# A change to a kernel

A Trainium2 kernel in raw Bass. Each change is traced through the code before it is run; then its result is given, and at the end why.

## The inputs

From the reference program:

~~~python
kernel_name = 'mk_decoder_postln_d1_seqx_r4_5c2a32'
~~~

The reference program's inputs, by name, type and shape:

~~~text
x: float32 [16, 112, 256]
ctx_2048: float32 [16, 375, 512]
mask_BxS2_if0: int32 [16, 375]
L0_attn_W_in: float32 [1024, 256]
L0_attn_conv_w: float32 [512, 4]
L0_attn_conv_b: float32 [512]
L0_attn_log_dt: float32 [512]
L0_attn_log_A_real: float32 [512, 8]
L0_attn_A_imag: float32 [512, 8]
L0_attn_C_re: float32 [512, 8]
L0_attn_C_im: float32 [512, 8]
L0_attn_D: float32 [512]
L0_attn_W_out: float32 [256, 512]
L0_xattn_W_in: float32 [256, 256]
L0_xattn_b_in: float32 [256]
L0_xattn_g_res: float32 [256]
L0_xattn_g_init: float32 [512]
L0_ffn_Wr: float32 [8, 256]
L0_ffn_br: float32 [8]
L0_ffn_W1: float32 [8, 1024, 256]
L0_ffn_b1: float32 [8, 1024]
L0_ffn_W2: float32 [8, 256, 1024]
L0_ffn_b2: float32 [8, 256]
~~~

## The kernel

This version passes the check below. Parts that the changes do not touch are left out, as marked.

~~~python
from contextlib import ExitStack
import math
import numpy as np
import concourse.bass as bass
from concourse import mybir
F32 = mybir.dt.float32
BF16 = mybir.dt.bfloat16
I32 = mybir.dt.int32
ALU = mybir.AluOpType
ACT = mybir.ActivationFunctionType
AX_X = mybir.AxisListType.X
NB, L, D = 16, 112, 256
H, MODES, TAPS = 512, 8, 4
C, PATCHES = 512, 375
NE, FF = 8, 1024
T = NB * L
P = 128
HT = H // P
DT = D // P
FT = FF // P
NC = 4
CB = NB // NC
CW = CB * L
NFFT = 2 * L
PT, PP = 3, 125
LO, LA = 16, L // 16
TILES = (T - NE) // P + NE
TPE = -(-T // P)
EPS = 1e-5
LOGP = -0.001
DECAY = -math.log(-math.expm1(LOGP))
BCOEF = math.exp(LOGP)
MAGIC = 1.5 * 2.0 ** 23
TWO_PI_HI = 6.28125
TWO_PI_LO = 2 * math.pi - TWO_PI_HI
PI_BELOW = 3.1415925
PAST = 1.0e4
def constant_columns():
    t = np.arange(L)
    parts = {}
    def put(name, a):
        full = np.zeros((P, a.shape[1]), np.float32)
        full[:a.shape[0]] = a
        parts[name] = full
    put("ident", np.eye(P))
    put("iota", np.tile(np.arange(P), (P, 1)))
    put("part", np.arange(P)[:, None])
    lags = list(LO * np.arange(LA)) + list(range(LO)) + [0.5]
    put("lags", np.tile(np.array(lags), (P, 1)))
# ... lines 50 to 70 left out
    put("seq_m16", np.tile(np.arange(NB) - NB, (P, 1)))
    put("expert_m8", np.tile(np.arange(NE) - NE, (P, NB)))
    not_first = np.ones((NE, NB))
    not_first[:, 0] = 0
    put("seq_reset", np.tile(not_first.ravel(), (P, 1)))
    put("tile_from", np.tile(P * np.arange(TPE), (P, NE)))
    put("tile_no", np.tile(np.arange(TILES).repeat(NE), (P, 1)))
# ... lines 78 to 82 left out
def need(engine, semaphore, value):
    if not (isinstance(value, int) and value <= 0):
        engine.wait_ge(semaphore, value)
def decoder_layer(nc, ins, out):
    at, _ = constant_columns()
    n_const = max(b for _, b in at.values())
    NLAG = LA + LO + 1
    with ExitStack() as ctx:
        def sb(name, shape, dt=F32):
            return ctx.enter_context(nc.sbuf_tensor(name, shape, dt))
        def sem(name):
            return ctx.enter_context(nc.semaphore(name))
        x2_rows = nc.dram_tensor("x2_rows", (T + 1, D), F32, kind="Internal").ap()
        ps = ctx.enter_context(nc.psum_tensor("ps", [P, 8, 512], F32))
        class Region:
            def __init__(self, tensor, words):
                self.tensor, self.words, self.used = tensor, words, 0
            def cut(self, words, rows=P):
                self.used += words
                assert self.used <= self.words, (self.used, self.words)
                return self.tensor[0:rows, self.used - words:self.used]
        consts = sb("consts", [P, n_const])
        n_early = at["eps"][1]
        def const(name, rows=P):
            a, b = at[name]
            return consts[0:rows, a:b]
        ident = const("ident")
        ones16 = sb("ones16", [P, P], BF16)
        tri16 = sb("tri16", [L, L], BF16)
        w_x = sb("w_x", [P, DT, D])
# ... lines 113 to 117 left out
        logits = sb("logits", [L, NB * NE])
        w1_flat = sb("w1", [P, NE * DT * FF])
        w1 = w1_flat[:, :].rearrange("p (e k f) -> p e k f", e=NE, k=DT)
        r = Region(w1_flat, NE * DT * FF)
        nm = HT * NLAG * MODES
        theta = r.cut(2 * nm)
        turns = r.cut(2 * nm)
        mag = r.cut(nm)
        n_prod = LA * LO * 2 * MODES
        k_prods = [w1_flat[:, 0:n_prod], w1_flat[:, n_prod:2 * n_prod], r.cut(n_prod)]
        assert 2 * n_prod <= 5 * nm
        k_tmp = r.cut(HT * LA * MODES).rearrange("p (h a m) -> p h a m", h=HT, a=LA)
        modes_a = r.cut(HT * LA * 2 * MODES).rearrange("p (h a m) -> p h a m", h=HT, a=LA)
        modes_c = r.cut(HT * LO * 2 * MODES).rearrange("p (h c m) -> p h c m", h=HT, c=LO)
        cplx = r.cut(HT * LA * MODES * 2).rearrange("p (s h a m) -> p s h a m", s=2, h=HT, a=LA)
        kern = r.cut(HT * L).rearrange("p (h l) -> p h l", h=HT)
        kern_t = r.cut(H, L)
        log_dt, dt, d_skip = r.cut(HT), r.cut(HT), r.cut(HT)
        ssm = r.cut(4 * HT * MODES).rearrange("p (s m) -> p s m", s=4)
        km = r.cut(24 * HT * MODES).rearrange("p (s m) -> p s m", s=24)
        conv_w = r.cut(HT * TAPS).rearrange("p (h w) -> p h w", h=HT)
        conv_b = r.cut(HT)
        conv_acc = r.cut(2 * CW).rearrange("p (r n) -> p r n", r=2)
        conv_x = r.cut(2 * CW).rearrange("p (r n) -> p r n", r=2)
        lens = r.cut(PATCHES, NB).bitcast(I32)
        ends = r.cut(4 * PATCHES, NB).rearrange("b (s n) -> b s n", s=4)
        ends_t = r.cut(PT * NB, PP)
        far = k_prods[2][0:PP, 0:T]
        pad_row = r.cut(D, 1)
        assert r.used >= 3 * DT * FF
        k_prods.append(r.cut(n_prod))
        fall = k_prods[3][0:L, 0:T]
        dt_count, recip_count, mag_count = [], [], []
        w2_flat = sb("w2", [P, NE * FT * D])
        w2 = w2_flat[:, :].rearrange("p (e m d) -> p e m d", e=NE, m=FT)
        r = Region(w2_flat, NE * FT * D)
        x_time = r.cut(NB * H, L).rearrange("p (b h) -> p b h", b=NB)
        hid_t = r.cut(DT * T).rearrange("p (k t) -> p k t", k=DT)
        w_in = r.cut(DT * 2 * H).rearrange("p (k h) -> p k h", k=DT)
        w_out = r.cut(HT * D).rearrange("p (k d) -> p k d", k=HT)
        spec = r.cut(3 * H, L).rearrange("p (s h) -> p s h", s=3)
        shared = sb("shared", [P, 2048])
        plug = shared[0:L, 0:T]
        decay = shared[0:L + 1, 0:T]
        b2 = shared[:, :].rearrange("p (e d) -> p e d", e=NE)
        N_B = 10176
        stage_b = sb("stage_b", [P, N_B])
        r = Region(stage_b, N_B)
        def two(words, rows=P):
            return r.cut(2 * words, rows).rearrange("p (r n) -> p r n", r=2)
        prod = r.cut(4 * H, L).rearrange("p (s h) -> p s h", s=4)
        y_spec = r.cut(2 * H, L).rearrange("p (s h) -> p s h", s=2)
        z_act, gated = two(HT * L), two(HT * L)
        x_res, x1, x2_sum, x2, ctx_sb = two(D, L), two(D, L), two(D, L), two(D, L), two(C, L)
        late = r.used
        x1_pre = r.cut(D, L)
        x1_t, x2_t = two(DT * L), two(DT * L)
        u = two(D, L + 1)
        decay_b = two(L, L + 1)
        ctx_sq = r.cut(C // 2, L).bitcast(BF16)
        small_b = r.cut(80, L)
        bn = [small_b[:, 0:6], small_b[:, 6:12]]
        mv = [[small_b[:, 12 + 4 * n + 2 * q:14 + 4 * n + 2 * q] for q in range(2)] for n in range(2)]
        nr = [[small_b[:, 20 + 8 * n + 4 * q:24 + 8 * n + 4 * q] for q in range(2)] for n in range(2)]
        cs = [small_b[:, 36 + 4 * q:40 + 4 * q] for q in range(2)]
        rr = [small_b[:, 44 + 4 * q:48 + 4 * q] for q in range(2)]
        r = Region(stage_b, N_B)
        run = stage_b[0:L, late:late + T]
        hits = r.cut(PT * T // 2, PP).bitcast(BF16).rearrange("p (k n) -> p k n", k=PT)
        assert r.used <= 6 * H + 4 * HT * L
        r = Region(stage_b, N_B)
        h_sb = r.cut(FF)
        h_t = two(FF)
        rows_t = two(D)
        y_sum, y_row = two(D), two(D)
        rows = r.cut(4 * D).rearrange("p (r n) -> p r n", r=4)
        rt = r.cut(9 * NB * NE).rearrange("p (s n) -> p s n", s=9)
        one_hot = r.cut(NB * NE // 2, L).bitcast(BF16)
        tile_n = r.cut(NE * TPE)
        per_e = r.cut(4 * NE).rearrange("p (s e) -> p s e", s=4)
        tile_hits = r.cut(TILES * NE)
        tile_e = r.cut(2 * (TILES + 1)).rearrange("p (s n) -> p s n", s=2)
        tile_expert = r.cut(TILES + 1).bitcast(I32)
        slot_f = r.cut(NB, L)
        slot_part, slot_tile = r.cut(NB, L), r.cut(NB, L)
        in_place = r.cut(NB * P // 2, L).bitcast(BF16).rearrange("p (b n) -> p b n", b=NB)
        in_tile = r.cut(NB * TILES, L).rearrange("p (b i) -> p b i", b=NB)
        token_parts = r.cut(NB * TILES, L).bitcast(BF16).rearrange("p (b s i) -> p b s i", b=NB, s=2)
        token_of = r.cut(TILES).bitcast(I32)
        token_f = r.cut(TILES)
        f_bn, f_mv, f_nr = r.cut(6), two(2), two(2)
        f_index = two(1).bitcast(I32)
        g_index = r.cut(4).bitcast(I32).rearrange("p (r n) -> p r n", r=4)
        loaded = {k: sem("loaded_" + k) for k in (
            "consts_early", "consts", "ssm", "w_in_x", "w_in_z", "conv", "w_out", "lens", "small", "b2", "w1", "w2", "pad")}
        hid_loaded = [sem(f"hid_loaded{c}") for c in range(NC)]
        far_set = sem("far_set")
        ones_set, tri_set = sem("ones_set"), sem("tri_set")
        b_step, ends_ps, ends_sb, hits_set, count_ps = (
            sem(s) for s in ("b_step", "ends_ps", "ends_sb", "hits_set", "count_ps"))
        run_set, plug_set, plug_scan, plug_ready, fall_step, decay_set, decay_kept = (
            sem(s) for s in ("run_set", "plug_set", "plug_scan", "plug_ready", "fall_step", "decay_set",
                             "decay_kept"))
        k_exp, k_pool, k_phase, k_recip, k_sin, k_prod_set, k_sum = (
            sem(s) for s in ("k_exp", "k_pool", "k_phase", "k_recip", "k_sin", "k_prod_set", "k_sum"))
        kern_ps, kern_sb, spec_ps, spec_set = (sem(s) for s in ("kern_ps", "kern_sb", "spec_ps", "spec_set"))
        in_ps, acc_set, tap_set, conv_done, act_x, xt_ps, xt_set = (
            sem(s) for s in ("in_ps", "acc_set", "tap_set", "conv_done", "act_x", "xt_ps", "xt_set"))
# ... lines 226 to 250 left out
        PRO, EPI = 6, 4
        F_PRO, F_UNROLL = 4, 4
        F_AHEAD = 3
        def b_steps(engine, step):
            for s in range(PRO):
                step(s // 2, s % 2)
            with engine.Fori(PRO // 2, NB // 2) as pair:
                for q in range(2):
                    step(pair, q)
            for s in range(NB, NB + EPI):
                step(s // 2, s % 2)
        def seq(pair, q, lag):
            par, half = (q - lag) % 2, pair + (q - lag) // 2
            b = 2 * half + par
            if isinstance(b, int) and not 0 <= b < NB:
                return None, par, half
            return b, par, half
        def f_steps(engine, step, finish=None):
# ... lines 269 to 271 left out
            with engine.Fori(1, 1 + groups) as group:
                for q in range(F_UNROLL):
                    step(group, q)
            used = engine.value_load(tile_expert[0:1, TILES:TILES + 1], min_val=TPE, max_val=TILES)
            def last_steps(s):
                def end(tiles):
                    for n in range(s, tiles + 2):
                        step(n // F_UNROLL, n % F_UNROLL, tiles)
                    if finish:
                        finish(tiles)
                if s == TILES:
                    end(TILES)
                    return
                with engine.If(used > s):
                    step(s // F_UNROLL, s % F_UNROLL)
                    last_steps(s + 1)
# ... lines 288 to 290 left out
        def tile_of(group, q, lag, tiles):
            place, g = (q - lag) % F_UNROLL, group + (q - lag) // F_UNROLL
            i = F_UNROLL * g + place
            if isinstance(i, int) and not 0 <= i < tiles:
                return None, place, g
            return i, place, g
        def apart(engine, *waits):
            waits = [(s, v if isinstance(v, int) else engine.snap(v)) for s, v in waits]
            if not all(isinstance(v, int) for _, v in waits):
                engine.wait_ge(loaded["consts"], 16)
            for s, v in waits:
                need(engine, s, v)
        K_PHASE = 7
        block = ctx.enter_context(nc.Block())
        @block.sync
        def _(sp):
            sp.dma_start(lens, ins["lens"]).then_inc(loaded["lens"], 16)
            sp.dma_start(consts[:, 0:n_early], ins["consts"][:, 0:n_early]).then_inc(loaded["consts_early"], 16)
            sp.dma_start(w_in[:, :, 0:H], ins["w_in"][:, :, 0:H]).then_inc(loaded["w_in_x"], 16)
            def load_hid(c):
                sp.dma_start(hid_t[:, :, c * CW:(c + 1) * CW], ins["x_t"][:, :, c * CW:(c + 1) * CW])\
                  .then_inc(hid_loaded[c], 16)
            load_hid(0)
            for dst, name in ((conv_w, "conv_w"), (conv_b, "conv_b"), (d_skip, "d_skip")):
                sp.dma_start(dst, ins[name]).then_inc(loaded["conv"], 16)
            for c in range(1, NC):
                load_hid(c)
            sp.dma_start(consts[:, n_early:], ins["consts"][:, n_early:]).then_inc(loaded["consts"], 16)
# ... lines 319 to 330 left out
            def step(pair, q):
                b, par, half = seq(pair, q, 4)
                if b is not None:
                    sp.wait_ge(x2_set, b + 1)
                    sp.dma_start(x2_rows[bass.ds(b * L, L), :], x2[:, par, :]).then_inc(x2_stored[par], 16)
                b, par, half = seq(pair, q, 1)
                if b is not None:
                    sp.wait_ge(dft_ps, b + 1)
                    sp.dma_start(w2_flat[:, bass.ds(b * H, H)], w2_pieces[:, bass.ds(b * H, H)])\
                      .then_inc(loaded["w2"], 16)
                b, par, half = seq(pair, q, 0)
                if b is None:
                    return
                need(sp, u_set, b - 1)
                sp.dma_start(ctx_sb[:, par, :], ins["ctx"][b, :, :]).then_inc(c_loaded[par], 16)
                need(sp, pre_set, b - 1)
                sp.dma_start(x_res[:, par, :], ins["x"][b, :, :]).then_inc(x_loaded[par], 16)
                if isinstance(b, int) and b == 0:
                    sp.wait_ge(spec_set, HT)
                    sp.wait_ge(xt_ps, HT * NC)
                    sp.wait_ge(loaded["pad"], 16)
                if not isinstance(b, int):
                    sp.wait_ge(decay_set, 1)
                sp.dma_start(w1[:, half, par, :], ins["w1"][:, half, par, :]).then_inc(loaded["w1"], 16)
            b_steps(sp, step)
# ... lines 356 to 362 left out
        def _(pool):
            g = nc.gpsimd
            g.memset(ones16[:, :], 1.0).then_inc(ones_set, 1)
            g.memset(pad_row, 0.0).then_inc(pad_set, 1)
            pool.wait_ge(loaded["consts_early"], 16)
            done = 0
            def link(ins_):
                nonlocal done
                done += 1
                ins_.then_inc(k_pool, 1)
                pool.wait_ge(k_pool, done)
            def mul(o, a, b):
                link(g.tensor_tensor(o, a, b, ALU.mult))
            def add(o, a, b):
                link(g.tensor_tensor(o, a, b, ALU.add))
            def sub(o, a, b):
                link(g.tensor_tensor(o, a, b, ALU.subtract))
            def scale(o, a, m, c=0.0):
                link(g.tensor_scalar(o, a, m, c, ALU.mult, ALU.add))
            a_re, a_im, c_re, c_im = (ssm[:, n, :] for n in range(4))
            K = [km[:, n, :] for n in range(24)]
# ... lines 384 to 411 left out
            pool.wait_ge(far_set, 1)
            g.tensor_scalar(hits[:, 0, :], far, 0.0, None, ALU.is_equal).then_inc(hits_set, 1)
            pool.wait_ge(k_recip, 2)
            mul(em1, th, den)
# ... lines 416 to 458 left out
            for h in range(HT):
                for a in range(LA):
                    last = g.tensor_tensor(
                        k_prods[h][:, a * LO * 2 * MODES:(a + 1) * LO * 2 * MODES].rearrange("p (c m) -> p c m", c=LO),
                        modes_c[:, h], modes_a[:, h, a].unsqueeze(1).to_broadcast([P, LO, 2 * MODES]), ALU.mult)
                last.then_inc(k_prod_set, 1)
            m_half = const("m_half", L)
            def rsqrt(o, a, tmp_, chain, count):
                g.tensor_tensor(tmp_, a, const("eps", a.shape[0]), ALU.add).then_inc(chain, 1)
                pool.wait_ge(chain, count + 1)
                return g.tensor_tensor(o, tmp_, m_half[0:o.shape[0]], ALU.pow)
            pool.wait_ge(loaded["consts"], 16)
            g.tensor_copy(tri16[:, :], const("earlier", L)).then_inc(tri_set, 1)
            def step(pair, q):
                b, par, half = seq(pair, q, 1)
                if b is not None:
                    pool.wait_ge(sq_set, b + 1)
                    need(pool, u_set, b - 1)
                    g.tensor_tensor(cs[par][:, 1:2], cs[par][:, 0:1], const("eps", L), ALU.add).then_inc(cs_step, 1)
                    pool.wait_ge(cs_step, b + 1)
                    g.tensor_tensor(rr[par][:, 0:1], cs[par][:, 1:2], m_half, ALU.pow).then_inc(cs_set, 1)
                b, par, half = seq(pair, q, 0)
                if b is not None:
                    pool.wait_ge(prod_set, b + 1)
                    need(pool, idft_ps, b)
                    g.tensor_tensor(y_spec[:, 0, :], prod[:, 0, :], prod[:, 1, :], ALU.subtract)
                    g.tensor_tensor(y_spec[:, 1, :], prod[:, 2, :], prod[:, 3, :], ALU.add).then_inc(y_set, 1)
                b, par, half = seq(pair, q, 2)
                if b is not None:
                    pool.wait_ge(mv1_set, b + 1)
                    need(pool, x1_set, b - 1)
                    need(pool, sum1_set, b - 1)
                    n_ = nr[0][par]
                    rsqrt(n_[:, 1:2], mv[0][par][:, 1:2], n_[:, 0:1], nr1_step, 5 * b).then_inc(nr1_step, 1)
                    pool.wait_ge(nr1_step, 5 * b + 2)
                    g.tensor_tensor(n_[:, 2:3], mv[0][par][:, 1:2], n_[:, 1:2], ALU.mult).then_inc(nr1_step, 1)
                    pool.wait_ge(nr1_step, 5 * b + 3)
                    g.tensor_tensor(n_[:, 2:3], n_[:, 2:3], n_[:, 1:2], ALU.mult).then_inc(nr1_step, 1)
                    pool.wait_ge(nr1_step, 5 * b + 4)
                    rsqrt(n_[:, 3:4], n_[:, 2:3], n_[:, 0:1], nr1_step, 5 * b + 4).then_inc(r1_set, 1)
                b, par, half = seq(pair, q, 3)
                if b is not None:
                    pool.wait_ge(mv2_set, b + 1)
                    need(pool, x2_set, b - 1)
                    rsqrt(nr[1][par][:, 1:2], mv[1][par][:, 1:2], nr[1][par][:, 0:1], nr2_step, b)\
                        .then_inc(r2_set, 1)
# ... lines 505 to 508 left out
            g.tensor_scalar(token_parts[:, :, 1, :], in_tile, const("part", L), None, ALU.mult)\
# ... lines 510 to 512 left out
            def take_index(i, place):
                g.tensor_copy(g_index[:, place, :], token_of[:, bass.ds(i, 1)]).then_inc(g_index_set, 1)
            def gather(place):
                g.indirect_dma_start(rows[:, place, :], None, x2_rows, bass.IndirectOffsetOnAxis(
                    ap=g_index[:, place, :], axis=0)).then_inc(rows_loaded[place], 16)
# ... lines 518 to 523 left out
            def f_step(group, q, tiles=TILES):
# ... lines 525 to 535 left out
                if i is not None:
                    g.tensor_tensor(f_nr[:, par, 0:1], f_mv[:, par, 1:2], const("eps"), ALU.add).then_inc(fn_step, 1)
                if ahead is not None:
                    gather(a_place)
# ... lines 540 to 548 left out
            def finish(tiles):
                for i in range(tiles + 1, min(tiles + F_AHEAD, TILES)):
                    pool.wait_ge(rows_loaded[i % 4], 16 * (i // 4 + 1))
                for place in range(4):
                    pool.wait_ge(rows_out[place], 16 * len(range(place, tiles, 4)))
            f_steps(pool, f_step, finish)
        @block.scalar
        def _(act):
# ... lines 557 to 566 left out
            def a_step(c, h):
                unit = HT * c + h
                par = h % 2
                act.wait_ge(in_ps, unit + 1)
                need(act, act_x, unit - 1)
                a.activation(conv_acc[:, par, :], ps[:, h, 0:CW], ACT.Copy, scale=conv_w[:, h, TAPS - 1:TAPS])\
                 .then_inc(acc_set, 1)
            def a_silu(unit, h):
                par = h % 2
                act.wait_ge(conv_done, unit + 1)
                need(act, xt_ps, unit - 1)
                a.activation(conv_x[:, par, :], conv_acc[:, par, :], ACT.Silu, bias=conv_b[:, h:h + 1])\
                 .then_inc(act_x, 1)
            def a_move(c, h):
                unit = HT * c + h
                act.wait_ge(xt_ps, unit + 1)
                a.activation(x_time[:, bass.ds(CB * c, CB), h * P:(h + 1) * P],
                             ps[0:L, 4 + h % 2, :].rearrange("p (b h) -> p b h", b=CB), ACT.Copy)\
                 .then_inc(xt_set, 1)
            def a_unit(c, h):
                before = (c, h - 1) if h else (c - 1, HT - 1)
                if not (isinstance(c, int) and before[0] < 0):
                    a_silu(HT * c + h - 1, (h - 1) % HT)
                if not (isinstance(c, int) and (c, h) == (NC - 1, HT - 1)):
                    a_step(*((c, h + 1) if h < HT - 1 else (c + 1, 0)))
                before2 = (c, h - 2) if h >= 2 else (c - 1, h + HT - 2)
                if not (isinstance(c, int) and before2[0] < 0):
                    a_move(*before2)
            act.wait_ge(loaded["conv"], 48)
            a_step(0, 0)
            for h in range(HT):
                a_unit(0, h)
                if h == 0:
                    act.wait_ge(k_phase, K_PHASE)
                    a.activation(theta, theta, ACT.Sin).then_inc(k_sin, 1)
            with act.Fori(1, NC - 1) as c:
                for h in range(HT):
                    a_unit(c, h)
            for h in range(HT):
                a_unit(NC - 1, h)
            a_silu(HT * NC - 1, HT - 1)
            a_move(NC - 1, HT - 2)
            a_move(NC - 1, HT - 1)
            for h in range(HT):
                tile = slice(h * P, (h + 1) * P)
                act.wait_ge(kern_ps, h + 1)
                a.activation(kern_t[:, tile], ps[0:L, 4, tile], ACT.Copy).then_inc(kern_sb, 1)
                act.wait_ge(spec_ps, h + 1)
                a.activation(spec[:, :, tile], ps[0:L, 5:8, tile], ACT.Copy).then_inc(spec_set, 1)
            def step(pair, q):
                b, par, half = seq(pair, q, 1)
                if b is not None:
                    act.wait_ge(c_loaded[par], 16 * (half + 1))
                    need(act, cs_set, b - 1)
                    need(act, sq_set, b)
                    a.activation(ctx_sq, ctx_sb[:, par, :], ACT.Square, scale=C ** -0.5, accum_out=cs[par][:, 0:1])\
                     .then_inc(sq_set, 1)
                b, par, half = seq(pair, q, 2)
                if b is not None:
                    act.wait_ge(decay_set, 1)
                    need(act, cross_ps, b - 1)
                    a.activation(decay_b[:, par, :], decay[:, bass.ds(b * L, L)], ACT.Copy).then_inc(decay_kept, 1)
                b, par, half = seq(pair, q, 0)
                if b is not None:
                    act.wait_ge(z_ps, b + 1)
                    need(act, gate_set, b - 1)
                    a.activation(z_act[:, par, :], ps[:, 2, 0:HT * L], ACT.Silu).then_inc(z_set, 1)
                b, par, half = seq(pair, q, 3)
                if b is not None:
                    act.wait_ge(x1t_ps, b + 1)
                    need(act, cross_ps, b - 1)
                    a.activation(x1_t[:, par, :], ps[:, 5, 0:DT * L], ACT.Copy).then_inc(x1t_set, 1)
                b, par, half = seq(pair, q, 4)
                if b is not None:
                    act.wait_ge(x2t_ps, b + 1)
                    need(act, logit_ps, b - 1)
                    a.activation(x2_t[:, par, :], ps[:, 7, 0:DT * L], ACT.Copy).then_inc(x2t_set, 1)
                if isinstance(pair, int) and (pair, q) == (0, 1):
                    act.wait_ge(plug_ready, 2)
                    a.activation(fall, fall, ACT.Exp, scale=-DECAY).then_inc(fall_step, 1)
            b_steps(act, step)
            def f_step(group, q, tiles=TILES):
# ... lines 649 to 653 left out
                if i is not None:
# ... lines 655 to 657 left out
                    for m in range(FT):
                        last = a.activation(h_t[:, par, m * P:(m + 1) * P],
                                            ps[:, 2 + m // 4, (m % 4) * P:(m % 4 + 1) * P], ACT.Relu,
                                            bias=b1[:, bass.ds(e * FT + m, 1)])
                    last.then_inc(ht_set, 1)
            def move_rows(i, place):
                par = place % 2
                act.wait_ge(rt_ps, i + 1)
                need(act, h_ps, i - 1)
                a.activation(rows_t[:, par, :], ps[:, 6, 0:D], ACT.Copy).then_inc(rt_set, 1)
# ... lines 668 to 671 left out
        def _(dve):
            v = nc.vector
            dve.wait_ge(loaded["lens"], 16)
            v.tensor_copy(ends[:, 0, :], lens).then_inc(b_step, 1)
            v.memset(ends[:, 1, :], 1.0).then_inc(b_step, 1)
            dve.wait_ge(b_step, 2)
            v.tensor_tensor_scan(ends[:, 2, :], ends[:, 1, :], ends[:, 0, :], 0.0, ALU.mult, ALU.add)\
             .then_inc(b_step, 1)
            dve.wait_ge(b_step, 3)
            v.tensor_scalar(ends[:, 2, :], ends[:, 2, :], 1.0, None, ALU.subtract).then_inc(b_step, 1)
            dve.wait_ge(b_step, 4)
            v.tensor_scalar(ends[:, 3, :], ends[:, 2, :], 0.0, float(L), ALU.is_lt, ALU.mult).then_inc(b_step, 1)
            dve.wait_ge(b_step, 5)
            v.tensor_tensor(ends[:, 2, :], ends[:, 2, :], ends[:, 3, :], ALU.add).then_inc(b_step, 1)
            dve.wait_ge(ends_ps, 1)
            v.tensor_copy(ends_t, ps[0:PP, 6, 0:PT * NB]).then_inc(ends_sb, 1)
            dve.wait_ge(loaded["consts_early"], 16)
            dve.wait_ge(k_pool, dt_count[0])
            done = 0
            def phase(ins_):
                nonlocal done
                done += 1
                ins_.then_inc(k_phase, 1)
                dve.wait_ge(k_phase, done)
            phase(v.tensor_tensor(
                theta[:, 0:nm].rearrange("p (h l m) -> p h l m", h=HT, l=NLAG),
                const("lags").unsqueeze(1).unsqueeze(3).to_broadcast([P, HT, NLAG, MODES]),
                km[:, 2, :].rearrange("p (h m) -> p h m", h=HT).unsqueeze(2).to_broadcast([P, HT, NLAG, MODES]),
                ALU.mult))
# ... lines 701 to 704 left out
            phase(v.scalar_tensor_tensor(theta, turns, -TWO_PI_LO, theta, ALU.mult, ALU.add))
            v.tensor_scalar(theta, theta, PI_BELOW, -PI_BELOW, ALU.min, ALU.max).then_inc(k_phase, 1)
            assert done + 1 == K_PHASE
            dve.wait_ge(ends_sb, 1)
            for k in range(1, PT):
                v.tensor_tensor(
                    hits[:, k, :].rearrange("p (b t) -> p b t", b=NB),
                    const("iota", PP)[:, 0:L].unsqueeze(1).to_broadcast([PP, NB, L]),
                    ends_t[:, k * NB:(k + 1) * NB].unsqueeze(2).to_broadcast([PP, NB, L]), ALU.is_equal)\
                 .then_inc(hits_set, 1)
            def a_step(c, h):
                unit = HT * c + h
                par = h % 2
                dve.wait_ge(acc_set, unit + 1)
                acc = conv_acc[:, par, :].rearrange("p (b t) -> p b t", b=CB)
                raw = ps[:, h, 0:CW].rearrange("p (b t) -> p b t", b=CB)
                for back in range(1, TAPS):
                    tap = TAPS - 1 - back
                    ins_ = v.scalar_tensor_tensor(acc[:, :, back:L], raw[:, :, 0:L - back],
                                                  conv_w[:, h, tap:tap + 1], acc[:, :, back:L],
                                                  ALU.mult, ALU.add)
                    if back < TAPS - 1:
                        ins_.then_inc(tap_set, 1)
                        dve.wait_ge(tap_set, (TAPS - 2) * unit + back)
                    else:
                        ins_.then_inc(conv_done, 1)
            dve.wait_ge(loaded["conv"], 48)
            dve.wait_ge(k_pool, recip_count[0])
            v.reciprocal(km[:, 5, :], km[:, 5, :]).then_inc(k_recip, 1)
            v.reciprocal(km[:, 6, :], km[:, 6, :]).then_inc(k_recip, 1)
            for h in range(HT):
                a_step(0, h)
            with dve.Fori(1, NC) as c:
                for h in range(HT):
                    a_step(c, h)
            for h in range(HT):
                dve.wait_ge(k_prod_set, h + 1)
                v.tensor_reduce(kern[:, h, :], k_prods[h].rearrange("p (l m) -> p l m", m=2 * MODES), AX_X, ALU.add)\
                 .then_inc(k_sum, 1)
                dve.wait_ge(k_sum, 2 * h + 1)
                v.tensor_tensor(kern[:, h, 0:1], kern[:, h, 0:1], d_skip[:, h:h + 1], ALU.add).then_inc(k_sum, 1)
                if h == 1:
                    for c in range(NC):
                        dve.wait_ge(count_ps, c + 1)
                        v.tensor_scalar(plug[:, c * CW:(c + 1) * CW], ps[0:L, 4 + c, 0:CW], 1.0, None, ALU.min)\
                         .then_inc(plug_set, 1)
            dve.wait_ge(loaded["consts"], 16)
            def normalize(o, src, m, rs):
                return v.tensor_scalar(o, src, m, rs, ALU.subtract, ALU.mult)
            def step(pair, q):
                if isinstance(pair, int) and (pair, q) == (1, 0):
                    dve.wait_ge(fall_step, 1)
                    v.scalar_tensor_tensor(plug, plug, const("part", L), fall, ALU.is_ge, ALU.mult)\
                     .then_inc(decay_set, 1)
                b, par, half = seq(pair, q, 3)
                if b is not None:
                    dve.wait_ge(r1_set, b + 1)
                    need(dve, x1t_ps, b - 1)
                    need(dve, sum1_set, b - 1)
                    normalize(x1[:, par, :], x1_pre, mv[0][par][:, 0:1], nr[0][par][:, 1:2]).then_inc(x1_set, 1)
                b, par, half = seq(pair, q, 0)
                if b is not None:
                    dve.wait_ge(dft_ps, b + 1)
                    dve.wait_ge(spec_set, HT)
                    need(dve, y_set, b)
                    for n, (x_part, k_part) in enumerate(((0, 0), (1, 1), (0, 1), (1, 2))):
                        last = v.tensor_tensor(prod[:, n, :], ps[0:L, x_part, :], spec[:, k_part, :], ALU.mult)
                    last.then_inc(prod_set, 1)
                b, par, half = seq(pair, q, 4)
                if b is not None:
                    dve.wait_ge(r2_set, b + 1)
                    need(dve, x2t_ps, b - 1)
                    need(dve, x2_stored[par], 16 * half)
                    normalize(x2[:, par, :], x2_sum[:, par, :], mv[1][par][:, 0:1], nr[1][par][:, 1:2])\
                        .then_inc(x2_set, 1)
                b, par, half = seq(pair, q, 2)
                if b is not None:
                    dve.wait_ge(cs_set, b + 1)
# ... lines 783 to 799 left out
                    dve.wait_ge(pre_set, b + 1)
                    v.bn_stats(bn[0], x1_pre).then_inc(bn1_set, 1)
                    apart(dve, (bn1_set, b + 1), (r1_set, b - 1))
                    v.bn_aggr(mv[0][par], bn[0]).then_inc(mv1_set, 1)
                b, par, half = seq(pair, q, 3)
                if b is not None:
                    dve.wait_ge(cross_ps, b + 1)
                    dve.wait_ge(x1_set, b + 1)
                    need(dve, x2_set, b - 1)
                    s2 = x2_sum[:, par, :]
                    v.scalar_tensor_tensor(s2, ps[0:L, 6, 0:D], nr[0][par][:, 3:4], x1[:, par, :],
                                           ALU.mult, ALU.add).then_inc(sum1_set, 1)
                    dve.wait_ge(sum1_set, b + 1)
                    v.tensor_tensor(s2, s2, ps[0:L, 6, D:2 * D], ALU.add).then_inc(sum2_set, 1)
                    dve.wait_ge(sum2_set, b + 1)
                    v.bn_stats(bn[1], s2).then_inc(bn2_set, 1)
                    apart(dve, (bn2_set, b + 1), (r2_set, b - 1))
                    v.bn_aggr(mv[1][par], bn[1]).then_inc(mv2_set, 1)
                b, par, half = seq(pair, q, 4)
                if b is not None:
                    dve.wait_ge(logit_ps, b + 1)
                    v.tensor_tensor(logits[:, bass.ds(b * NE, NE)], ps[0:L, 7, 256:256 + NE], b_r[:, :],
                                    ALU.add).then_inc(logit_set, 1)
                if isinstance(pair, int) and (pair, q) == (0, 0):
                    dve.wait_ge(plug_set, NC)
                    dve.wait_ge(run_set, 2)
                    v.tensor_tensor_scan(plug, run, plug, 0.0, ALU.mult, ALU.add).then_inc(plug_scan, 1)
                    dve.wait_ge(plug_scan, 1)
                    v.tensor_scalar(plug, plug, -1.0, 0.0, ALU.add, ALU.max).then_inc(plug_ready, 1)
                    dve.wait_ge(plug_ready, 1)
                    v.tensor_scalar(fall, plug, const("part", L), 0.0, ALU.subtract, ALU.max).then_inc(plug_ready, 1)
                    dve.wait_ge(loaded["small"], 16 * 9)
                    for k in range(DT):
                        v.tensor_scalar(w_x[:, k, :], w_x[:, k, :], g_res[:, k:k + 1], None, ALU.mult).then_inc(b_step, 1)
                    v.tensor_scalar(g_init[:, :], g_init[:, :], BCOEF, None, ALU.mult).then_inc(b_step, 1)
            b_steps(dve, step)
            done = 0
            def link(ins_):
                nonlocal done
                done += 1
                ins_.then_inc(r_step, 1)
                dve.wait_ge(r_step, done)
            dve.wait_ge(logit_set, NB)
            dve.wait_ge(x2t_set, NB)
            for q in range(2):
                dve.wait_ge(x2_stored[q], 16 * NB // 2)
            be = lambda x, n=L: x[0:n].rearrange("p (b e) -> p b e", b=NB)
            lg = logits[:, :].rearrange("p (b e) -> p b e", b=NB)
            best, key, first = rt[0:L, 0, 0:NB], rt[0:L, 1, :], rt[0:L, 2, 0:NB]
            m8 = const("expert_m8", L)
            link(v.tensor_reduce(best, lg, AX_X, ALU.max))
            link(v.tensor_tensor(be(key), lg, best.unsqueeze(2).to_broadcast([L, NB, NE]), ALU.is_equal))
            link(v.tensor_tensor(key, key, m8, ALU.mult))
            link(v.tensor_reduce(first, be(key), AX_X, ALU.min))
            link(v.tensor_tensor(be(rt[0:L, 3, :]), be(m8), first.unsqueeze(2).to_broadcast([L, NB, NE]),
                                 ALU.is_equal))
            chosen = rt[0:L, 3, :]
            v.tensor_copy(one_hot, chosen).then_inc(one_hot_set, 1)
            dve.wait_ge(rank_ps, 1)
            tot, run_, excl = rt[:, 4, :], rt[:, 5, :], rt[:, 6, :]
            link(v.tensor_copy(tot.rearrange("p (e b) -> p b e", b=NB),
                               ps[:, 1, 0:NB * NE].rearrange("p (b e) -> p b e", b=NB)))
            link(v.tensor_tensor_scan(run_, const("seq_reset"), tot, 0.0, ALU.mult, ALU.add))
            link(v.tensor_tensor(excl, run_, tot, ALU.subtract))
            count = run_.rearrange("p (e b) -> p e b", b=NB)[:, :, NB - 1:NB]
            tn = tile_n.rearrange("p (e j) -> p e j", e=NE)
            link(v.tensor_tensor(tn, count.to_broadcast([P, NE, TPE]),
                                 const("tile_from").rearrange("p (e j) -> p e j", e=NE), ALU.is_gt))
            link(v.tensor_reduce(per_e[:, 0, :], tn, AX_X, ALU.add))
            link(v.memset(per_e[:, 1, :], 1.0))
# ... lines 870 to 880 left out
            v.tensor_tensor(in_tile, slot_tile.unsqueeze(2).to_broadcast([L, NB, TILES]),
                            const("iota", L)[:, 0:TILES].unsqueeze(1).to_broadcast([L, NB, TILES]), ALU.is_equal)\
             .then_inc(in_tile_set, 1)
            link(v.scalar_tensor_tensor(slot_part, slot_tile, -float(P), slot_f, ALU.mult, ALU.add))
            for b in range(NB):
                v.tensor_scalar(in_place[:, b, :], const("iota", L), slot_part[:, b:b + 1], None, ALU.is_equal)\
                 .then_inc(place_set, 1)
            link(v.tensor_tensor(tile_hits.rearrange("p (i e) -> p i e", e=NE),
                                 const("tile_no").rearrange("p (i e) -> p i e", e=NE),
                                 per_e[:, 2, :].unsqueeze(1).to_broadcast([P, TILES, NE]), ALU.is_ge))
            link(v.tensor_reduce(tile_e[:, 0, 0:TILES], tile_hits.rearrange("p (i e) -> p i e", e=NE), AX_X, ALU.add))
            v.tensor_copy(tile_e[:, 1, TILES:TILES + 1], per_e[:, 2, NE - 1:NE])
            link(v.tensor_scalar(tile_e[:, 1, 0:TILES], tile_e[:, 0, 0:TILES], float(NE - 1), None, ALU.min))
            v.tensor_copy(tile_expert, tile_e[:, 1, :]).then_inc(experts_set, 1)
            dve.wait_ge(token_ps, 1)
# ... lines 896 to 931 left out
        def _(pe):
            m = nc.tensor
            pe.wait_ge(loaded["consts_early"], 16)
            pe.wait_ge(b_step, 6)
            for k in range(PT):
                last = m.transpose(ps[0:PP, 6, k * NB:(k + 1) * NB], ends[:, 2, k * PP:(k + 1) * PP],
                                   ident[0:NB, 0:NB])
            last.then_inc(ends_ps, 1)
            def a_in(c, h):
                unit = HT * c + h
                need(pe, conv_done, unit - HT + 1)
                for k in range(DT):
                    last_ = m.matmul(ps[:, h, 0:CW], w_in[:, k, h * P:(h + 1) * P],
                                     hid_t[:, k, bass.ds(c * CW, CW)], start=(k == 0), stop=(k == DT - 1))
                last_.then_inc(in_ps, 1)
            def a_turn(unit, h):
                pe.wait_ge(act_x, unit + 1)
                need(pe, xt_set, unit - 1)
                for b in range(CB):
                    last_ = m.transpose(ps[0:L, 4 + h % 2, b * P:(b + 1) * P],
                                        conv_x[:, h % 2, b * L:(b + 1) * L], ident)
                last_.then_inc(xt_ps, 1)
            def a_unit(c, h):
                a_in(c, h)
                if not (isinstance(c, int) and c == 0 and h < 2):
                    a_turn(HT * c + h - 2, (h - 2) % HT)
            pe.wait_ge(loaded["w_in_x"], 16)
            pe.wait_ge(hid_loaded[0], 16)
            for h in range(HT):
                a_unit(0, h)
            for c in range(1, NC):
                pe.wait_ge(hid_loaded[c], 16)
            with pe.Fori(1, NC) as c:
                for h in range(HT):
                    a_unit(c, h)
            a_turn(HT * NC - 2, HT - 2)
            a_turn(HT * NC - 1, HT - 1)
            pe.wait_ge(xt_set, HT * NC)
            pe.wait_ge(hits_set, PT)
            pe.wait_ge(ones_set, 1)
            for c in range(NC):
                for k in range(PT):
                    last = m.matmul(ps[0:L, 4 + c, 0:CW], ones16[0:PP, 0:L], hits[:, k, c * CW:(c + 1) * CW],
                                    start=(k == 0), stop=(k == PT - 1))
                last.then_inc(count_ps, 1)
            def spectrum_and_z(pair, q):
                b, par, half = seq(pair, q, 0)
                if b is not None:
                    need(pe, prod_set, b)
                    m.matmul(ps[0:L, 0, :], const("f_re", L), x_time[:, b, :], start=True, stop=True)
                    m.matmul(ps[0:L, 1, :], const("f_im", L), x_time[:, b, :], start=True, stop=True)\
                     .then_inc(dft_ps, 1)
                b, par, half = seq(pair, q, 0)
                if b is not None:
                    need(pe, z_set, b)
                    for h in range(HT):
                        for k in range(DT):
                            last_ = m.matmul(ps[:, 2, h * L:(h + 1) * L], w_in[:, k, H + h * P:H + (h + 1) * P],
                                             hid_t[:, k, bass.ds(b * L, L)], start=(k == 0), stop=(k == DT - 1))
                    last_.then_inc(z_ps, 1)
            pe.wait_ge(loaded["w_in_z"], 16)
            pe.wait_ge(loaded["consts"], 16)
            spectrum_and_z(0, 0)
            pe.wait_ge(plug_set, NC)
            for h in range(HT):
                tile = slice(h * P, (h + 1) * P)
                pe.wait_ge(k_sum, 2 * (h + 1))
                m.transpose(ps[0:L, 4, tile], kern[:, h, :], ident).then_inc(kern_ps, 1)
                pe.wait_ge(kern_sb, h + 1)
                need(pe, spec_set, h)
                for s, name in enumerate(("f_re", "f_im0", "f_d")):
                    last = m.matmul(ps[0:L, 5 + s, tile], const(name, L), kern_t[:, tile], start=True, stop=True)
                last.then_inc(spec_ps, 1)
            pe.wait_ge(loaded["w_out"], 16)
            pe.wait_ge(loaded["small"], 16 * 9)
            pe.wait_ge(spec_set, HT)
            def step(pair, q):
                if not (isinstance(pair, int) and (pair, q) == (0, 0)):
                    spectrum_and_z(pair, q)
                b, par, half = seq(pair, q, 1)
                if b is not None:
                    pe.wait_ge(y_set, b + 1)
                    need(pe, gate_set, b)
                    for h in range(HT):
                        for s, name in enumerate(("g_re", "g_im")):
                            last_ = m.matmul(ps[:, 3, h * L:(h + 1) * L], y_spec[:, s, h * P:(h + 1) * P],
                                             const(name, L), start=(s == 0), stop=(s == 1))
                    last_.then_inc(idft_ps, 1)
                b, par, half = seq(pair, q, 3)
                if b is not None:
                    pe.wait_ge(x1_set, b + 1)
                    need(pe, x1t_set, b)
                    for k in range(DT):
                        last_ = m.transpose(ps[:, 5, k * L:(k + 1) * L], x1[:, par, k * P:(k + 1) * P],
                                            ident[0:L, 0:L])
                    last_.then_inc(x1t_ps, 1)
                b, par, half = seq(pair, q, 2)
                if b is not None:
                    pe.wait_ge(gate_set, b + 1)
                    need(pe, pre_set, b)
                    for h in range(HT):
                        last_ = m.matmul(ps[0:L, 4, 0:D], gated[:, par, h * L:(h + 1) * L], w_out[:, h, :],
                                         start=(h == 0), stop=(h == HT - 1))
                    last_.then_inc(out_ps, 1)
                b, par, half = seq(pair, q, 4)
                if b is not None:
                    pe.wait_ge(x2_set, b + 1)
                    need(pe, x2t_set, b)
                    need(pe, logit_set, b)
                    for k in range(DT):
                        last_ = m.transpose(ps[:, 7, k * L:(k + 1) * L], x2[:, par, k * P:(k + 1) * P],
                                            ident[0:L, 0:L])
                    last_.then_inc(x2t_ps, 1)
                b, par, half = seq(pair, q, 3)
                if b is not None:
                    pe.wait_ge(x1t_set, b + 1)
                    pe.wait_ge(b_step, 6 + DT + 1)
                    need(pe, sum2_set, b)
                    for k in range(DT):
                        m.matmul(ps[0:L, 6, 0:D], x1_t[:, par, k * L:(k + 1) * L], w_x[:, k, :],
                                 start=(k == 0), stop=(k == DT - 1))
                    pe.wait_ge(u_set, b + 1)
                    pe.wait_ge(decay_kept, b + 1)
                    m.matmul(ps[0:L, 6, D:2 * D], decay_b[:, par, :], u[:, par, :], start=True, stop=True)\
                     .then_inc(cross_ps, 1)
                b, par, half = seq(pair, q, 4)
                if b is not None:
                    pe.wait_ge(x2t_set, b + 1)
                    for k in range(DT):
                        last_ = m.matmul(ps[0:L, 7, 256:256 + NE], x2_t[:, par, k * L:(k + 1) * L], w_r[:, k, :],
                                         start=(k == 0), stop=(k == DT - 1))
                    last_.then_inc(logit_ps, 1)
# ... lines 1064 to 1066 left out
            m.matmul(ps[0:L, 0, 0:NB * NE], tri16[:, :], one_hot, start=True, stop=True)
            m.matmul(ps[:, 1, 0:NB * NE], ones16[0:L, :], one_hot, start=True, stop=True).then_inc(rank_ps, 1)
            pe.wait_ge(parts_set, 1)
            for b in range(NB):
                pe.wait_ge(place_set, b + 1)
                last = m.matmul(ps[:, 2, 0:2 * TILES], in_place[:, b, :],
                                token_parts[:, b, :, :].rearrange("p s i -> p (s i)"), start=(b == 0),
                                stop=(b == NB - 1))
            last.then_inc(token_ps, 1)
            def turn_rows(i, place, gr):
                pe.wait_ge(rows_loaded[place], 16 * (gr + 1))
                need(pe, rt_set, i)
                for k in range(DT):
                    last_ = m.transpose(ps[:, 6, k * P:(k + 1) * P], rows[:, place, k * P:(k + 1) * P], ident)
                last_.then_inc(rt_ps, 1)
# ... lines 1082 to 1119 left out
def kernel(**inputs):
# ... lines 1121 to 1125 left out
    def rows(x, tiles):
        return x.reshape(tiles, P, *x.shape[1:]).swapaxes(0, 1)
    _, table = constant_columns()
    laid = {
        "consts": table,
        "lens": a["mask_BxS2_if0"],
        "x": a["x"],
        "x_t": rows(a["x"].reshape(T, D).T, DT),
# ... lines 1134 to 1148 left out
        "b_r": a["ffn_br"].reshape(1, NE),
        "w1": a["ffn_W1"].transpose(0, 2, 1).reshape(NE, DT, P, FF).transpose(2, 0, 1, 3),
        "b1": a["ffn_b1"].reshape(NE, FT, P).transpose(2, 0, 1).reshape(P, NE * FT),
        "w2": a["ffn_W2"].transpose(0, 2, 1).reshape(NE, FT, P, D).transpose(2, 0, 1, 3),
# ... lines 1153 to 1156 left out
    for name, x in laid.items():
        x = _np.ascontiguousarray(x)
        arrays[f"in_{name}"] = x
        ins[name] = nc.dram_tensor(f"in_{name}", x.shape, _mybir.dt.from_np(x.dtype), kind="ExternalInput").ap()
    out = nc.dram_tensor("out_0", (T, D), F32, kind="ExternalOutput").ap()
# ... lines 1162 to 1165 left out
~~~

## The check

Each version is built for the chip and then run in the instruction-level simulator with its race detector on. The run must end, and the outputs must be finite and agree with the reference within bounds. A version can fail by a data race, a semaphore race, a deadlock, NaN or inf, wrong values, a read of memory that it has not written, or a refusal by the build. The simulator fills memory that was never written with NaN and refuses most reads of bytes that still belong to an earlier tile. The race detector takes semaphore waits and drains, with what follows from them, as order. Queue order serves between TensorE's matmuls and transposes, except in the row-tile case below; on another engine it does not order a compute instruction's write after an earlier compute instruction's read, whatever the distance. It also counts as data races, when nothing orders them, two engines on one PSUM bank and 32-partition quadrant, reads included; two matmuls from different row tiles of one tiling mode into one bank and quadrant; and two Pool instructions in which different Q7 cores both read or both write the same 16 partitions, the cores being counted from each operand's start partition. A wait on an engine's compute instruction covers its earlier compute instructions. Most reads of SBUF or PSUM bytes last written under another tensor's name are refused, padding included.

## Change 1, to the kernel above

~~~diff
--- before.py
+++ after.py
@@ -743,19 +743,10 @@
                  .then_inc(k_sum, 1)
                 dve.wait_ge(k_sum, 2 * h + 1)
                 v.tensor_tensor(kern[:, h, 0:1], kern[:, h, 0:1], d_skip[:, h:h + 1], ALU.add).then_inc(k_sum, 1)
-                if h == 1:
-                    for c in range(NC):
-                        dve.wait_ge(count_ps, c + 1)
-                        v.tensor_scalar(plug[:, c * CW:(c + 1) * CW], ps[0:L, 4 + c, 0:CW], 1.0, None, ALU.min)\
-                         .then_inc(plug_set, 1)
             dve.wait_ge(loaded["consts"], 16)
             def normalize(o, src, m, rs):
                 return v.tensor_scalar(o, src, m, rs, ALU.subtract, ALU.mult)
             def step(pair, q):
-                if isinstance(pair, int) and (pair, q) == (1, 0):
-                    dve.wait_ge(fall_step, 1)
-                    v.scalar_tensor_tensor(plug, plug, const("part", L), fall, ALU.is_ge, ALU.mult)\
-                     .then_inc(decay_set, 1)
                 b, par, half = seq(pair, q, 3)
                 if b is not None:
                     dve.wait_ge(r1_set, b + 1)
@@ -821,6 +812,11 @@
                     v.tensor_tensor(logits[:, bass.ds(b * NE, NE)], ps[0:L, 7, 256:256 + NE], b_r[:, :],
                                     ALU.add).then_inc(logit_set, 1)
                 if isinstance(pair, int) and (pair, q) == (0, 0):
+                    for c in range(NC):
+                        dve.wait_ge(count_ps, c + 1)
+                        v.tensor_scalar(plug[:, c * CW:(c + 1) * CW], ps[0:L, 4 + c, 0:CW], 1.0, None, ALU.min)\
+                         .then_inc(plug_set, 1)
+                if isinstance(pair, int) and (pair, q) == (0, 1):
                     dve.wait_ge(plug_set, NC)
                     dve.wait_ge(run_set, 2)
                     v.tensor_tensor_scan(plug, run, plug, 0.0, ALU.mult, ALU.add).then_inc(plug_scan, 1)
@@ -832,6 +828,10 @@
                     for k in range(DT):
                         v.tensor_scalar(w_x[:, k, :], w_x[:, k, :], g_res[:, k:k + 1], None, ALU.mult).then_inc(b_step, 1)
                     v.tensor_scalar(g_init[:, :], g_init[:, :], BCOEF, None, ALU.mult).then_inc(b_step, 1)
+                if isinstance(pair, int) and (pair, q) == (1, 0):
+                    dve.wait_ge(fall_step, 1)
+                    v.scalar_tensor_tensor(plug, plug, const("part", L), fall, ALU.is_ge, ALU.mult)\
+                     .then_inc(decay_set, 1)
             b_steps(dve, step)
             done = 0
             def link(ins_):
@@ -967,13 +967,6 @@
             a_turn(HT * NC - 2, HT - 2)
             a_turn(HT * NC - 1, HT - 1)
             pe.wait_ge(xt_set, HT * NC)
-            pe.wait_ge(hits_set, PT)
-            pe.wait_ge(ones_set, 1)
-            for c in range(NC):
-                for k in range(PT):
-                    last = m.matmul(ps[0:L, 4 + c, 0:CW], ones16[0:PP, 0:L], hits[:, k, c * CW:(c + 1) * CW],
-                                    start=(k == 0), stop=(k == PT - 1))
-                last.then_inc(count_ps, 1)
             def spectrum_and_z(pair, q):
                 b, par, half = seq(pair, q, 0)
                 if b is not None:
@@ -992,7 +985,6 @@
             pe.wait_ge(loaded["w_in_z"], 16)
             pe.wait_ge(loaded["consts"], 16)
             spectrum_and_z(0, 0)
-            pe.wait_ge(plug_set, NC)
             for h in range(HT):
                 tile = slice(h * P, (h + 1) * P)
                 pe.wait_ge(k_sum, 2 * (h + 1))
@@ -1002,9 +994,16 @@
                 for s, name in enumerate(("f_re", "f_im0", "f_d")):
                     last = m.matmul(ps[0:L, 5 + s, tile], const(name, L), kern_t[:, tile], start=True, stop=True)
                 last.then_inc(spec_ps, 1)
+            pe.wait_ge(spec_set, HT)
+            pe.wait_ge(hits_set, PT)
+            pe.wait_ge(ones_set, 1)
+            for c in range(NC):
+                for k in range(PT):
+                    last = m.matmul(ps[0:L, 4 + c, 0:CW], ones16[0:PP, 0:L], hits[:, k, c * CW:(c + 1) * CW],
+                                    start=(k == 0), stop=(k == PT - 1))
+                last.then_inc(count_ps, 1)
             pe.wait_ge(loaded["w_out"], 16)
             pe.wait_ge(loaded["small"], 16 * 9)
-            pe.wait_ge(spec_set, HT)
             def step(pair, q):
                 if not (isinstance(pair, int) and (pair, q) == (0, 0)):
                     spectrum_and_z(pair, q)
~~~

### Trace

1. The diff, hunk by hunk:
   - DVE kern loop: the `count_ps` waits and the four `plug` minimums (PSUM banks 4 to 7, `plug_set`) leave `h == 1`.
   - DVE `step` head: the `decay_set` product leaves the start of (1,0).
   - DVE `step` tail: the minimums arrive at the end of (0,0), and the scan chain (`plug`, `run`, `fall`, `plug_ready`, `w_x`, `g_init`) moves to the end of (0,1).
   - DVE tail: the `decay_set` product lands at the end of (1,0).
   - PE: the count matmuls leave the place before `spectrum_and_z`, together with their `hits_set` and `ones_set` waits.
   - PE: `pe.wait_ge(plug_set, NC)` before the kern transposes goes.
   - PE: the count matmuls now follow the spectrum loop, after `spec_set` HT; the later `spec_set` wait moves up to them.

2. PSUM banks 4 to 7 at the new matmul place. ACT reads bank 4 for `kern_t` and banks 5:8 for `spec`. `pe.wait_ge(spec_set, HT)` with HT = 4 covers ACT's last copy and its earlier ones, so overwriting is ordered. The removed `plug_set` wait protected DVE's reads from the transposes; those reads now come after the transposes, so it has nothing left to protect there.

3. Can PE overwrite counts before DVE reads them? Bank 4 is next written by the `out_ps` matmul of b = 0 at step (1,0), behind `gate_set` 1. Bank 5 waits on `x1_set` 1, bank 6 comes after `x1t_set` 1, and bank 7 waits on `x2_set` 1. The `x1_set` and `x2_set` increments are DVE instructions later than the (0,0) minimums. The instruction that increments `gate_set` is left out. Banks 5 to 7 are held by printed lines.

4. Deadlock over the moved chain? DVE (0,0) needs `dft_ps` 1 and `spec_set` 4, then `count_ps` 1 to 4, which PE issues without needing step (0,0) of DVE. ACT's (0,1) ends on `plug_ready` 2, given by DVE at the end of (0,1); DVE's printed needs there are `dft_ps` 2, `y_set` 1 and `run_set` 2. ACT then gives `fall_step`, DVE (1,0) ends with `decay_set`, and ACT's (1,0) `decay_b` copy waits for it. For `prod` of b = 2, PE needs only `prod_set` 2 before the DFT, so z of b = 2 being blocked on ACT does not hold DVE. The printed lines show no cycle; lag-2 lines of `step` are partly left out.

5. `run` is `stage_b[0:L, late:late + T]`. `late` is 3072 + 896 + 896 + 4·512 + 1024 = 7936, so `run` spans words 7936 to 9727. It overlaps `x1_pre`, `x1_t`, `x2_t`, `u` and part of `decay_b`. Scanning one step later, at (0,1), precedes DVE's lag-2 work, and `decay_b` waits for `decay_set`. The printed lines give no earlier writer.

6. `fall` and `far` sit in `w1_flat`. Do early `w1` loads reach `fall`? Pieces b = 0 to 5 cover words 0 to 6143; `fall` is cut after `assert r.used >= 3 * DT * FF`, which is 6144. Later pieces wait for `decay_set` 1.

7. `hits` is now read later; who else owns those bytes? `r = Region(stage_b, N_B)` restarts at zero, and `hits` takes PT·T/2 = 3·1792/2 = 2688 words on 125 partitions. `prod` is `r.cut(4 * H, L)`, words 0 to 2047; `y_spec` is words 2048 to 3071. Both lie over `hits`.

8. What orders the `prod` write of b = 0 after PE's `hits` reads? DVE at (0,0) runs `dve.wait_ge(dft_ps, b + 1)` with value 1, `dve.wait_ge(spec_set, HT)`, and `need(dve, y_set, b)` with 0, which is no wait. Formerly the count matmuls preceded `spectrum_and_z(0, 0)` on PE, so `dft_ps` 1 covered them. Now `dft_ps` 1 is raised before them. `spec_set` 4 releases both PE's matmuls and DVE's `prod` multiply.

9. Could another wait supply the order? DVE's `count_ps` waits stand at the end of (0,0), after `prod` is written. PE waits on `hits_set` and `ones_set`, both raised earlier. The earlier branch in the step, lag 3, gives None at b = 0. So DVE writes words 0 to 2047 on partitions 0 to 111 while PE reads them as bf16 `hits`, with no edge either way. Pool's `y_spec` write, behind `prod_set` 1 only, hits words 2048 to 2687 similarly. The Trainium skill's architecture page describes engines as parallel processors ordered only by semaphores.

10. Ranking: the unordered `prod` write against the `hits` reads exists on every schedule, in the first step. Corrupted counts, possibly wrong or NaN, would only follow from it. The forecast is a data race on `stage_b`.

Verdict before the run: it fails with a data race (chance of passing: 3 in 100).

### Result

The version failed with a data race.

~~~text
RaceCondition: Single-core race (core 0)
READ(stage_b) without proper synchronization with prior op WRITE(stage_b) which is DVE instruction #75, but this READ is only synchronized with DVE instructions through #74.
Prior Instruction I-2538 : DVE TensorTensor wait:S[spec_set]>=4 out=[dt.float32@stage_b_set:[[10176, 112], [1, 512]]] in=[dt.float32@ps_set:[[4096, 112], [1, 512]], dt.float32@w2_set+14848:[[16384, 112], [1, 512]]] op=AluOpType.mult 
Current Instruction I-3844 :  PE Matmult wait:S[ones_set]>=1 out=[dt.float32@ps_set+2048:[[4096, 112], [1, 448]]] in=[dt.bfloat16@stage_b_set:[[20352, 125], [1, 448]], dt.bfloat16@ones16_set:[[128, 125], [1, 112]]] start_tensor_calc=True stop_tensor_calc=False tile_size=(128, 128) tile_position=(0, 0) 
~~~

## Trying a fix

Steps 8 and 9 found it: I-2538, DVE instruction #75, writes `prod` behind `spec_set` 4; I-3844, PE's first count matmul, reads `hits`. A `count_ps` wait before `step` orders them. Moving the `g_init` product past `prod_set` 2 also loses its cover by `y_set` 2; a `b_step` wait orders it, in case no left-out line does.

~~~diff
--- before.py
+++ after.py
@@ -745,4 +745,5 @@
                 v.tensor_tensor(kern[:, h, 0:1], kern[:, h, 0:1], d_skip[:, h:h + 1], ALU.add).then_inc(k_sum, 1)
             dve.wait_ge(loaded["consts"], 16)
+            dve.wait_ge(count_ps, NC)
             def normalize(o, src, m, rs):
                 return v.tensor_scalar(o, src, m, rs, ALU.subtract, ALU.mult)
@@ -829,4 +830,5 @@
                         v.tensor_scalar(w_x[:, k, :], w_x[:, k, :], g_res[:, k:k + 1], None, ALU.mult).then_inc(b_step, 1)
                     v.tensor_scalar(g_init[:, :], g_init[:, :], BCOEF, None, ALU.mult).then_inc(b_step, 1)
+                    dve.wait_ge(b_step, 6 + DT + 1)
                 if isinstance(pair, int) and (pair, q) == (1, 0):
                     dve.wait_ge(fall_step, 1)
~~~

`count_ps` 4 follows every `hits` read, so `prod`, and `y_spec` behind `prod_set` 1, come later. PE reaches the counts without DVE's `step`, so no cycle arises. `b_step` reaches 6 + 2 + 1 = 9 from DVE's own earlier instructions. That second wait guards a likely `g_init` reader among left-out lag-2 lines. The remaining risk is another order, lost by the moves, that rests on left-out lines. Chance of passing: 87 in 100.

The patched version passed the check.

The run confirms that the four `count_ps` increments close the race; the patched version was not run on a chip. The patch cures the fault and keeps every moved instruction, but gives up the overlap of the first `prod` with the counts. The wait could also stand in `step`, before `prod` of b = 0. The `b_step` wait guesses at a `g_init` reader in left-out lines; no run tested it alone, so it may be surplus.

## Why change 1 failed

The deciding rule is the check's: a read and a write of the same bytes on two engines need a semaphore wait or a drain, or what follows from one, between them. It comes from the race detector, which takes waits and drains as order. Before the change, the count matmuls stood ahead of `spectrum_and_z(0, 0)`, so `dft_ps` 1 covered their reads. DVE's own `count_ps` waits at `h == 1`, ahead of `step`, covered them as well. The change moved the matmuls behind `dft_ps` 1 and those waits behind the `prod` write, so both covers were lost.

A chip could be harmed too: the multiply can replace the hit flags before PE reads them.

The trace in hindsight. The forecast was right. Step 8 decided it, after step 7 found the shared words. Steps 3 and 4 left doubts on the unprinted `gate_set` increment and lag-2 lines, and step 5 on earlier writers of `run`. The patched version keeps the moved instructions, so under the checker those places hold. Step 9's second overlap, `y_spec` against `hits`, is likely a fault too, not named by the message; in the patched version `prod_set` 1 comes after the `count_ps` wait, which orders it.

To carry over. When matmuls are moved later on PE, list every buffer they read that shares words with another, and check that the next writer's wait still comes after the moved reads; here `dft_ps` stopped covering `hits`. Check in the same way each wait moved later on the writer's engine; here the `count_ps` waits had moved behind the `prod` write.
